# Gated recurrent token mixing and feed-forward block with adaptive modulation

A Trainium2 kernel in raw Bass, and a series of changes to it. Each change is traced through the code, then its result is given.

The kernel runs `attention` and then `feed_forward` over blocks of 512 tokens, with the first and last block peeled and a `Fori` loop between them on every engine. The sync engine loads and stores rows, the vector engine does layer norm, mixing, the scan and gating, the scalar engine does activations and scaled copies, gpsimd forms low parts and, in `attention`, the residual sums, and the tensor engine does transposes and matmuls. The inputs of the projection and feed-forward matmuls are split into a high and a low part and multiplied as three products. Pieces travel through small rings: three slots of `mixed_in`, four of `in_hi` and `in_lo`, and six PSUM banks for projections. Semaphores that count upward over all blocks order each writer against its readers.

## The inputs

The reference program's inputs, by name, type and shape:

~~~text
L0_attn_x: float32 [2, 4096, 512]
L0_attn_x_r: float32 [1, 1, 512]
L0_attn_x_w: float32 [1, 1, 512]
L0_attn_x_k: float32 [1, 1, 512]
L0_attn_x_v: float32 [1, 1, 512]
L0_attn_x_a: float32 [1, 1, 512]
L0_attn_x_g: float32 [1, 1, 512]
L0_attn_W_r: float32 [512, 512]
L0_attn_W_w: float32 [512, 512]
L0_attn_W_k: float32 [512, 512]
L0_attn_W_v: float32 [512, 512]
L0_attn_W_a: float32 [512, 512]
L0_attn_W_g: float32 [512, 512]
L0_attn_W_out: float32 [512, 512]
L0_attn_b_out: float32 [512]
L0_attn_gn_w: float32 [512]
L0_attn_gn_b: float32 [512]
L0_ffn_W1: float32 [512, 2048]
L0_ffn_b1: float32 [2048]
L0_ffn_W2: float32 [2048, 512]
L0_ffn_b2: float32 [512]
L0_c: float32 [2, 512]
L0_wmod: float32 [512, 3072]
~~~

## The kernel

This version passes the check below. Parts that the changes do not touch are left out, as marked.

~~~python
from contextlib import ExitStack
import concourse.bass as bass
from concourse import mybir
from concourse.alu_op_type import AluOpType as ALU
F32 = mybir.dt.float32
F32R = mybir.dt.float32r
ACT = mybir.ActivationFunctionType
P = 128
D = 512
KC = D // P
TOK = 512
SUB = TOK // P
HEADS = 16
GROUP = D // HEADS
GPC = P // GROUP
INTER = 2048
JC = INTER // P
LN_EPS = 1e-5
GN_EPS = 0.00064
GATE_MIN = 0.25
PROJ = ["k", "a", "v", "w", "r", "g"]
NP = len(PROJ)
PIECES = NP * KC
HI_RING = 4
F32_RING = 3
GATE_RING = 3
PROJ_BANKS = 6
AUX = [6, 7]
STEPS = 2 * KC - 1
STAGES = 6
def wait(engine, semaphore, value):
    if not isinstance(value, int) or value > 0:
        engine.wait_ge(semaphore, value)
def split_product(pe, acc, a_hi, a_lo, b_hi, b_lo, first, last):
    pe.matmul(acc, a_hi, b_hi, start=first, stop=False)
    pe.matmul(acc, a_hi, b_lo, start=False, stop=False)
    return pe.matmul(acc, a_lo, b_hi, start=False, stop=last)
def moments_steps(dve, step, steps_before, stats, mean, var_eps, scratch):
    mean_e, mean_o, m2_e, m2_o = (stats[:, :, q] for q in (1, 4, 2, 5))
    diff, m2 = scratch[:, 0, :], scratch[:, 1, :]
    dve.tensor_tensor(diff, mean_e, mean_o, ALU.subtract).then_inc(step, 1)
    dve.scalar_tensor_tensor(m2, m2_e, D * LN_EPS, m2_o, ALU.add, ALU.add).then_inc(step, 1)
    dve.tensor_tensor(mean, mean_e, mean_o, ALU.add).then_inc(step, 1)
    dve.wait_ge(step, steps_before + 3)
    dve.scalar_tensor_tensor(diff, diff, 0.25, diff, ALU.mult, ALU.mult).then_inc(step, 1)
    dve.tensor_scalar(mean, mean, 0.5, None, ALU.mult).then_inc(step, 1)
    dve.wait_ge(step, steps_before + 5)
    dve.scalar_tensor_tensor(var_eps, m2, 1.0 / D, diff, ALU.mult, ALU.add).then_inc(step, 1)
MOMENT_STEPS = 6
def setup_block(nc, tag, wmod, silu_in, bias_row, shift_q, scale_q, gate_q, batches,
                shift, scale, gate, bias, weights):
    wmod_view = wmod.rearrange("(k p) n -> p k n", p=P)
    loads = [wmod_view[:, :, q * D:(q + 1) * D] for q in (scale_q, shift_q, gate_q)]
    n_mod = len(loads)
    loads += [source for source, _, _ in weights]
    with ExitStack() as ctx:
        def sb(name, shape, dt=F32):
            return ctx.enter_context(nc.sbuf_tensor(f"{tag}_{name}", shape, dt))
        def sem(name):
            return ctx.enter_context(nc.semaphore(f"{tag}_{name}"))
        stage = sb("stage", [P, STAGES, KC, D])
        cT = sb("cT", [P, KC, batches])
        sig = sb("sig", [P, KC, batches])
        silu = sb("silu", [P, KC, batches])
        raw = sb("raw", [P, batches, D])
        sign = sb("sign", [P, batches, D])
        size = sb("size", [P, batches, D])
        columns = ctx.enter_context(nc.psum_tensor(f"{tag}_columns", [P, 512], F32))
        rows = ctx.enter_context(nc.psum_tensor(f"{tag}_rows", [P, batches, 512], F32))
# ... lines 70 to 79 left out
        def taken_by_pool(n):
            return n % 3 == 2
# ... lines 82 to 93 left out
        def arrived(engine, n):
            engine.wait_ge(stage_in[n % STAGES], 16 * (n // STAGES + 1))
        with nc.Block() as block:
            @block.sync
            def _(sp):
                sp.dma_start(cT[:], silu_in).then_inc(c_in, 16)
                sp.dma_start(bias, bias_row.partition_broadcast(P)).then_inc(bias_in, 16)
                for n, source in enumerate(loads):
                    stage_free(sp, n)
                    sp.dma_start(stage[:, n % STAGES], source).then_inc(stage_in[n % STAGES], 16)
                sp.wait_ge(bias_in, 16)
            @block.scalar
            def _(act):
                act.wait_ge(c_in, 16)
                act.activation(sig[:], cT[:], ACT.Sigmoid).then_inc(sig_ready, 1)
                for n, (_, hi, _) in enumerate(weights):
                    arrived(act, n_mod + n)
                    act.activation(hi, stage[:, (n_mod + n) % STAGES], ACT.Copy).then_inc(hi_done, 1)
            @block.tensor
            def _(pe):
                pe.wait_ge(silu_ready, 1)
                for n in range(2):
                    arrived(pe, n)
                    for c in range(KC):
                        at = (n * KC + c) * batches
                        for k in range(KC):
                            last = pe.matmul(columns[:, at:at + batches],
                                             stage[:, n, k, c * P:(c + 1) * P], silu[:, k, :],
                                             start=k == 0, stop=k == KC - 1)
                    last.then_inc(mod_done, 1)
                arrived(pe, 2)
                for b in range(batches):
                    for k in range(KC):
                        last = pe.matmul(rows[:, b, :], silu[:, k, b:b + 1].broadcast_to([P, P]),
                                         stage[:, 2, k, :], start=k == 0, stop=k == KC - 1)
                last.then_inc(mod_done, 1)
            @block.vector
            def _(dve):
                dve.wait_ge(sig_ready, 1)
                dve.tensor_tensor(silu[:], cT[:], sig[:], ALU.mult).then_inc(silu_ready, 1)
                dve.wait_ge(mod_done, 3)
                got = columns[:, 0:2 * KC * batches].rearrange("p (n c b) -> p n b c", n=2, c=KC)
                for b in range(batches):
                    dve.tensor_scalar(scale[:, b, :], got[:, 0, b, :], 1.0, None, ALU.add)
                    dve.tensor_copy(shift[:, b, :], got[:, 1, b, :])
                dve.tensor_scalar(raw[:], rows[:], 2.0, None, ALU.mult).then_inc(chain, 1)
                dve.wait_ge(chain, 1)
                dve.tensor_scalar(sign[:], raw[:], 0.0, 0.5, ALU.is_ge, ALU.subtract)\
                   .then_inc(chain, 1)
                dve.scalar_tensor_tensor(size[:], raw[:], -1.0, raw[:], ALU.mult, ALU.max)\
                   .then_inc(chain, 1)
                dve.wait_ge(chain, 3)
                dve.scalar_tensor_tensor(gate, size[:], 2 * GATE_MIN, sign[:], ALU.max, ALU.mult)
                for n, (_, hi, lo) in enumerate(weights):
                    if not taken_by_pool(n):
                        dve.wait_ge(hi_done, n + 1)
                        dve.tensor_tensor(lo, stage[:, (n_mod + n) % STAGES], hi.bitcast(F32),
                                          ALU.subtract).then_inc(lo_dve, 1)
            @block.gpsimd
            def _(pool):
                for n, (_, hi, lo) in enumerate(weights):
                    if taken_by_pool(n):
                        pool.wait_ge(hi_done, n + 1)
                        pool.tensor_tensor(lo, stage[:, (n_mod + n) % STAGES], hi.bitcast(F32),
                                           ALU.subtract).then_inc(lo_pool, 1)
def attention(nc, x, x2, mixes, w_proj, w_out, b_out, gn, cT, wmod, identity, centering,
              group_mean, keep_in, batches, seq):
    tokens = x.shape[0]
    blocks = tokens // TOK
    per_batch = seq // TOK
    x_view = x.rearrange("(n p) d -> n p d", p=P)
    x2_view = x2.rearrange("(n p) d -> n p d", p=P)
    with ExitStack() as ctx:
        def sb(name, shape, dt=F32):
            return ctx.enter_context(nc.sbuf_tensor(name, shape, dt))
        def sem(name):
            return ctx.enter_context(nc.semaphore(name))
        w_hi = sb("w_hi", [P, NP + 1, KC, D], F32R)
        w_lo = sb("w_lo", [P, NP + 1, KC, D], F32R)
        modulation = sb("modulation", [P, batches, 2, KC])
        gate = sb("gate", [P, batches, D])
        bias = sb("bias", [P, D])
        views = [w.rearrange("(k p) n -> p k n", p=P) for w in (*w_proj, w_out)]
        setup_block(nc, "sa", wmod, cT, b_out, 0, 1, 2, batches, modulation[:, :, 0, :],
                    modulation[:, :, 1, :], gate[:],
                    bias[:], [(v, w_hi[:, m], w_lo[:, m]) for m, v in enumerate(views)])
        ident = sb("ident", [P, P])
        center = sb("center", [P, P])
        g_mean = sb("g_mean", [P, GPC])
        mix = sb("mix", [P, PIECES])
        unmix = sb("unmix", [P, PIECES])
        gn_wb = sb("gn_wb", [P, 2, KC])
        keep = sb("keep", [P, blocks + 1])
        current = sb("current", [P, 2, KC])
        keep_now = sb("keep_now", [P, 1])
        half = sb("half", [P, SUB * HEADS])
        state = sb("state", [P, KC])
        xt = sb("xt", [P, SUB, D])
        stats = sb("stats", [P, SUB, 6])
        mean = sb("mean", [P, SUB])
        scratch = sb("scratch", [P, 2, SUB])
        var_eps = sb("var_eps", [P, SUB])
        rstd = sb("rstd", [P, SUB])
        hT = sb("hT", [P, KC, 1 + TOK])
        mixed_in = sb("mixed_in", [P, F32_RING, TOK])
        in_hi = sb("in_hi", [P, HI_RING, TOK], F32R)
        in_lo = sb("in_lo", [P, HI_RING, TOK], F32R)
# ... lines 201 to 209 left out
        ps = ctx.enter_context(nc.psum_tensor("ps", [P, 8, 512], F32))
# ... lines 211 to 249 left out
        def aux(n):
            return ps[:, AUX[n % 2]]
        def proj_bank(n):
            return ps[:, n % PROJ_BANKS]
# ... lines 254 to 258 left out
        def output_done(i, m, o):
            return STEPS * NP * i + STEPS * m + KC + o
        block = ctx.enter_context(nc.Block())
        @block.sync
        def _(sp):
            loads = [(ident, identity), (center, centering), (g_mean, group_mean),
                     (mix, mixes), (gn_wb, gn), (keep, keep_in)]
            for tile, source in loads:
                sp.dma_start(tile[:], source).then_inc(const_in, 16)
            def load_x(b):
                wait(sp, t_done, SUB * b)
                sp.dma_start(xt[:], x_view[bass.ds(SUB * b, SUB)].rearrange("s p d -> p s d"))\
                  .then_inc(x_in, 16)
            def residual(j):
                def load(s):
                    if s >= 2:
                        sp.wait_ge(x2_out[s % 2], 16 * (2 * j + 1))
                    sp.dma_start(res[:, s % 2], x_view[SUB * j + s]).then_inc(res_in[s % 2], 16)
                def store(s):
                    sp.wait_ge(x2_ready, SUB * j + s + 1)
                    sp.dma_start(x2_view[SUB * j + s], res[:, s % 2]).then_inc(x2_out[s % 2], 16)
                load(0)
                load(1)
                for s in range(2, SUB):
                    store(s - 2)
                    load(s)
                store(SUB - 2)
                store(SUB - 1)
            def both_stored(j):
                for s in range(2):
                    sp.wait_ge(x2_out[s], 16 * 2 * (j + 1))
            def body(i, before, after):
                if before:
                    residual(i - 1)
                    both_stored(i - 1)
                if after:
                    load_x(i + 1)
            load_x(0)
            body(0, False, True)
            with sp.Fori(1, blocks - 1) as i:
                body(i, True, True)
            body(blocks - 1, True, False)
            residual(blocks - 1)
            both_stored(blocks - 1)
        @block.tensor
        def _(pe):
            def bank_free(i, n):
                n -= PROJ_BANKS
                if n < 0:
                    n, i = n + PIECES, i - 1
                m, o = divmod(n, KC)
                if PROJ[m] == "v":
                    wait(pe, v_out, KC * i + o + 1)
                else:
                    wait(pe, act_out, (PIECES - KC) * i + n + 1 - (KC if m > 2 else 0))
            def project(i, m, k):
                n = m * KC + k
# ... lines 316 to 326 left out
            def transpose_x(b):
                for s in range(SUB):
                    pe.wait_ge(xn_ready, SUB * b + s + 1)
                    if s < 2 and isinstance(b, int) and b < 2:
                        wait(pe, h_ready, SUB * (b - 1) + s + 3)
                    elif s < 2:
                        pe.wait_ge(out_biased, SUB * (b - 2) + s + 3)
# ... lines 334 to 338 left out
                    last.then_inc(t_done, 1)
            def center_chunk(i, c, after):
                pe.wait_ge(gate_used, 3 * KC * i + 2 * KC + c + 1)
                if c >= 2:
                    pe.wait_ge(centered, KC * i + c - 1)
                elif after:
                    pe.wait_ge(h_ready, SUB * (i + 1) + c + 3)
# ... lines 346 to 349 left out
            def variance(i, c):
                pe.wait_ge(squared, KC * i + c + 1)
                if c == 0:
                    pe.wait_ge(centered, KC * i + KC)
                for s in range(SUB):
                    at = s * HEADS + c * GPC
                    last = pe.matmul(aux(0)[:, at:at + GPC], square[:, c % 2, s * P:(s + 1) * P],
                                     g_mean[:], start=True, stop=True)
                last.then_inc(var_done, 1)
            def widen(j, s):
                pe.wait_ge(wide_set, SUB * j + s + 1)
# ... lines 361 to 368 left out
            def output(j):
                pe.wait_ge(y_lo_set, KC * (j + 1))
                for s in range(SUB):
# ... lines 372 to 380 left out
                    last.then_inc(out_done, 1)
            def body(i, before, after):
                for k in range(KC):
                    project(i, 0, k)
                    if before and k in (1, 2):
                        widen(i - 1, 2 * k - 2)
                        widen(i - 1, 2 * k - 1)
                for k in range(KC):
                    project(i, 1, k)
                if before:
                    output(i - 1)
                for m in (2, 3, 4):
                    for k in range(KC):
                        project(i, m, k)
                if after:
                    transpose_x(i + 1)
                for k in range(KC):
                    project(i, 5, k)
                    if k < 2:
                        center_chunk(i, 2 * k, after)
                        center_chunk(i, 2 * k + 1, after)
                    else:
                        variance(i, 2 * k - 4)
                        variance(i, 2 * k - 3)
# ... lines 405 to 414 left out
        def _(act):
            def scale_prev(b, m, c):
                n = m * KC + c
                if n == 0:
                    act.wait_ge(h_ready, SUB * (b + 1))
                    wait(act, carried, b)
                wait(act, lo_ready, PIECES * b + n + 1 - F32_RING)
                act.activation(mixed_in[:, n % F32_RING], hT[:, c, 0:TOK], ACT.Copy,
                               scale=mix[:, n:n + 1]).then_inc(prev_scaled, 1)
            def out_of_psum(i, m):
                name = PROJ[m]
                func = ACT.Tanh if name == "k" else ACT.Sigmoid
                for o in range(KC):
                    if name == "k":
                        wait(act, y_lo_set, KC * (i - 1) + o + 1)
                        target = u[:, o, :]
                    elif name == "g":
                        wait(act, gated, KC * (i - 1) + o + 1)
                        target = g_sig[:, o, :]
                    else:
                        n = {"a": 0, "w": 1, "r": 2}[name] * KC + o
                        wait(act, gate_used, 3 * KC * i + n + 1 - GATE_RING)
                        target = gates[:, n % GATE_RING]
                    act.wait_ge(proj_step, output_done(i, m, o))
                    act.activation(target, proj_bank(m * KC + o), func,
                                   scale=-1.0 if name == "w" else 1.0).then_inc(act_out, 1)
            def modulated(b):
                wait(act, mix_ready, PIECES * b)
                if not (isinstance(b, int) and b == 0):
                    act.activation(hT[:, :, 0:1], hT[:, :, TOK:TOK + 1], ACT.Copy,
                                   scale=keep_now[:]).then_inc(carried, 1)
                for s in range(SUB):
                    act.wait_ge(t_done, SUB * b + s + 1)
                    if s == SUB - 1:
                        wait(act, carried, b)
                    for c in range(KC):
                        last = act.activation(
                            hT[:, c, 1 + s * P:1 + (s + 1) * P], aux(s + 1)[:, c * P:(c + 1) * P],
                            ACT.Identity, bias=current[:, 0, c:c + 1],
                            scale=current[:, 1, c:c + 1])
                    last.then_inc(h_ready, 1)
            def group_affine(j):
                for c in range(KC):
                    act.wait_ge(normed, SUB * (j + 1))
                    act.activation(u[:, c, :], u[:, c, :], ACT.Identity, bias=gn_wb[:, 1, c:c + 1],
                                   scale=gn_wb[:, 0, c:c + 1]).then_inc(affine, 1)
            def center_out(i, c):
                act.wait_ge(center_done, KC * i + c + 1)
                act.activation(u[:, c, :], aux(c + 1), ACT.Copy).then_inc(centered, 1)
            def body(i, before, after):
                for c in range(KC):
                    scale_prev(i, 1, c)
                if before:
                    group_affine(i - 1)
                out_of_psum(i, 0)
                for m in range(1, NP - 1):
                    for c in range(KC):
                        scale_prev(i, m + 1, c)
                    if PROJ[m] != "v":
                        out_of_psum(i, m)
                if after:
                    modulated(i + 1)
                for c in range(KC):
                    if after:
                        scale_prev(i + 1, 0, c)
                    center_out(i, c)
                out_of_psum(i, NP - 1)
            act.wait_ge(const_in, 6 * 16)
            act.wait_ge(const_set, 3)
            modulated(0)
            for c in range(KC):
                scale_prev(0, 0, c)
            body(0, False, True)
            with act.Fori(1, blocks - 1) as i:
                body(i, True, True)
            body(blocks - 1, True, False)
            group_affine(blocks - 1)
        @block.vector
        def _(dve):
            def layer_norm(b):
                dve.tensor_scalar(current[:], modulation[:, b // per_batch], 1.0, None, ALU.mult)
                dve.tensor_scalar(keep_now[:], keep[:, bass.ds(b, 1)], 1.0, None, ALU.mult)
                dve.wait_ge(x_in, 16 * (b + 1))
                for s in range(SUB):
                    dve.bn_stats(stats[:, s, :], xt[:, s, :]).then_inc(ln_stats, 1)
                dve.wait_ge(ln_stats, SUB * (b + 1))
                moments_steps(dve, ln_step, MOMENT_STEPS * b, stats, mean[:], var_eps[:], scratch)
                dve.wait_ge(ln_rstd, b + 1)
                for s in range(SUB):
                    dve.tensor_scalar(xt[:, s, :], xt[:, s, :], mean[:, s:s + 1],
                                      rstd[:, s:s + 1], ALU.subtract, ALU.mult)\
                       .then_inc(xn_ready, 1)
            def mix_piece(b, m, c):
                n = m * KC + c
                made = mixed_in[:, n % F32_RING]
                dve.wait_ge(prev_scaled, PIECES * b + n + 1)
                dve.scalar_tensor_tensor(made, hT[:, c, 1:1 + TOK], unmix[:, n:n + 1], made,
                                         ALU.mult, ALU.add).then_inc(mix_ready, 1)
                dve.wait_ge(mix_ready, PIECES * b + n + 1)
                wait(dve, proj_step, input_used(b, n - HI_RING) if n >= HI_RING or
                     not isinstance(b, int) or b > 0 else 0)
                dve.tensor_copy(in_hi[:, n % HI_RING], made).then_inc(hi_ready, 1)
            def use_a(i, c):
                dve.wait_ge(act_out, 5 * KC * i + KC + c + 1)
                dve.tensor_tensor(u[:, c, :], u[:, c, :], gates[:, c % GATE_RING], ALU.mult)\
                   .then_inc(gate_used, 1)
            def use_v(i, c):
                dve.wait_ge(proj_step, output_done(i, 2, c))
                dve.wait_ge(gate_used, 3 * KC * i + c + 1)
                dve.tensor_tensor(u[:, c, :], u[:, c, :], proj_bank(2 * KC + c), ALU.mult)\
                   .then_inc(v_out, 1)
            def scan(i, c):
                dve.wait_ge(act_out, 5 * KC * i + 2 * KC + c + 1)
                dve.wait_ge(v_out, KC * i + c + 1)
                wait(dve, state_kept, KC * (i - 1) + c + 1)
                dve.tensor_tensor_scan(u[:, c, :], gates[:, (KC + c) % GATE_RING], u[:, c, :],
                                       state[:, c:c + 1], ALU.mult, ALU.add)\
                   .then_inc(gate_used, 1)
            def keep_state(i, c):
                dve.wait_ge(gate_used, 3 * KC * i + KC + c + 1)
                dve.tensor_scalar(state[:, c:c + 1], u[:, c, TOK - 1:TOK],
                                  keep[:, bass.ds(i + 1, 1)], None, ALU.mult)\
                   .then_inc(state_kept, 1)
            def use_r(i, c):
                dve.wait_ge(act_out, 5 * KC * i + 3 * KC + c + 1)
                dve.wait_ge(state_kept, KC * i + c + 1)
                dve.tensor_tensor(u[:, c, :], u[:, c, :], gates[:, (2 * KC + c) % GATE_RING],
                                  ALU.mult).then_inc(gate_used, 1)
            def group_variance(j):
                dve.wait_ge(var_done, KC * (j + 1))
                dve.tensor_scalar(g_var[:], aux(0)[:, 0:SUB * HEADS], GN_EPS, None, ALU.add)\
                   .then_inc(g_var_set, 1)
# ... lines 547 to 554 left out
            def normalise(j, s):
                dve.wait_ge(wide_done, SUB * j + s + 1)
                part = u[:, :, s * P:(s + 1) * P]
                dve.tensor_tensor(part, part, aux(s + 1).rearrange("p (c t) -> p c t", c=KC),
                                  ALU.mult).then_inc(normed, 1)
            def gate_y(j, c):
                dve.wait_ge(affine, KC * j + c + 1)
# ... lines 562 to 565 left out
            def scale_output(j, s):
                slot = scaled[:, s % 2]
                dve.wait_ge(out_done, SUB * j + s + 1)
                if s >= 2:
                    dve.wait_ge(x2_ready, SUB * j + s - 1)
                dve.tensor_tensor(slot, aux(s + 1), bias[:], ALU.add).then_inc(out_biased, 1)
                dve.wait_ge(out_biased, SUB * j + s + 1)
                dve.tensor_tensor(slot, slot, gate[:, j // per_batch, :], ALU.mult)\
                   .then_inc(out_scaled, 1)
            def body(i, before, after):
                j = i - 1
                if before:
                    group_variance(j)
                    wide(j, 0)
                    wide(j, 1)
                mix_piece(i, 1, 0)
                mix_piece(i, 1, 1)
                if before:
                    normalise(j, 0)
                    wide(j, 2)
                    normalise(j, 1)
                    wide(j, 3)
                mix_piece(i, 1, 2)
                if before:
                    normalise(j, 2)
                    normalise(j, 3)
                    for c in range(KC):
                        gate_y(j, c)
                mix_piece(i, 1, 3)
                for c in range(KC):
                    mix_piece(i, 2, c)
                for c in range(KC):
                    use_a(i, c)
                if before:
                    for s in range(SUB):
                        scale_output(j, s)
                for c in range(KC):
                    mix_piece(i, 3, c)
                for c in range(KC):
                    use_v(i, c)
                for c in range(KC):
                    mix_piece(i, 4, c)
                for c in range(KC):
                    scan(i, c)
                    keep_state(i, c)
                if after:
                    layer_norm(i + 1)
                for c in range(KC):
                    mix_piece(i, 5, c)
                for c in range(KC):
                    use_r(i, c)
                if after:
                    for c in range(KC):
                        mix_piece(i + 1, 0, c)
            dve.wait_ge(const_in, 6 * 16)
            dve.wait_ge(const_set, 3)
            dve.tensor_scalar(unmix[:], mix[:], -1.0, 1.0, ALU.mult, ALU.add).then_inc(unmix_set, 1)
            dve.wait_ge(unmix_set, 1)
            layer_norm(0)
            for c in range(KC):
                mix_piece(0, 0, c)
            body(0, False, True)
            with dve.Fori(1, blocks - 1) as i:
                body(i, True, True)
# ... lines 630 to 639 left out
        def _(pool):
# ... lines 641 to 650 left out
            def group_rstd(j):
                pool.wait_ge(g_var_set, j + 1)
                pool.tensor_tensor(g_rstd[:], g_var[:], half[:], ALU.pow)\
                    .then_inc(g_rstd_set, 1)
            def square_chunk(i, c):
                pool.wait_ge(centered, KC * i + c + 1)
                wait(pool, var_done, KC * i + c - 1)
                pool.tensor_tensor(square[:, c % 2], u[:, c, :], u[:, c, :], ALU.mult)\
                    .then_inc(squared, 1)
            def y_lo_chunk(j, c):
                pool.wait_ge(y_hi_set, KC * j + c + 1)
                pool.tensor_tensor(y_lo[:, c, :], u[:, c, :], y_hi[:, c, :].bitcast(F32),
                                   ALU.subtract).then_inc(y_lo_set, 1)
            def residual(j, s):
                pool.wait_ge(out_scaled, SUB * j + s + 1)
                pool.wait_ge(res_in[s % 2], 16 * (2 * j + s // 2 + 1))
                pool.tensor_tensor(res[:, s % 2], scaled[:, s % 2], res[:, s % 2], ALU.add)\
                    .then_inc(x2_ready, 1)
            def body(i, before, after):
                if before:
                    group_rstd(i - 1)
                for c in range(KC - 1):
                    lo_piece(i, 1, c)
                if before:
                    for c in range(KC):
                        y_lo_chunk(i - 1, c)
                lo_piece(i, 1, KC - 1)
                for c in range(KC):
                    lo_piece(i, 2, c)
                if before:
                    for s in range(SUB):
                        residual(i - 1, s)
                for m in (3, 4):
                    for c in range(KC):
                        lo_piece(i, m, c)
                if after:
                    layer_norm_rstd(i + 1)
                for c in range(KC):
                    lo_piece(i, 5, c)
                for c in range(KC):
                    if after:
                        lo_piece(i + 1, 0, c)
                    square_chunk(i, c)
# ... lines 694 to 709 left out
def feed_forward(nc, x2, out, w1, w2, b1_in, b2, cT, wmod, identity, batches, seq):
    tokens = x2.shape[0]
    blocks = tokens // TOK
    per_batch = seq // TOK
    x2_view = x2.rearrange("(n p) d -> n p d", p=P)
    out_view = out.rearrange("(n p) d -> n p d", p=P)
    F2_STEPS = JC + SUB - 1
    with ExitStack() as ctx:
        def sb(name, shape, dt=F32):
            return ctx.enter_context(nc.sbuf_tensor(name, shape, dt))
        def sem(name):
            return ctx.enter_context(nc.semaphore(name))
        w1_hi = sb("w1_hi", [P, KC, INTER], F32R)
        w1_lo = sb("w1_lo", [P, KC, INTER], F32R)
        w2_hi = sb("w2_hi", [P, JC, D], F32R)
        w2_lo = sb("w2_lo", [P, JC, D], F32R)
        modulation = sb("f_modulation", [P, batches, 2, KC])
        gate = sb("f_gate", [P, batches, D])
        bias = sb("f_bias", [P, D])
        w1_view = w1.rearrange("(k p) n -> p k n", p=P)
        w2_view = w2.rearrange("(j p) n -> p j n", p=P)
        weights = [(w1_view[:, :, q * D:(q + 1) * D], w1_hi[:, :, q * D:(q + 1) * D],
                    w1_lo[:, :, q * D:(q + 1) * D]) for q in range(INTER // D)]
        weights += [(w2_view[:, q:q + KC, :], w2_hi[:, q:q + KC, :], w2_lo[:, q:q + KC, :])
                    for q in range(0, JC, KC)]
        setup_block(nc, "sf", wmod, cT, b2, 3, 4, 5, batches, modulation[:, :, 0, :],
                    modulation[:, :, 1, :], gate[:],
                    bias[:], weights)
        ident = sb("f_ident", [P, P])
        b1 = sb("b1", [P, JC])
        current = sb("f_current", [P, 2, KC])
        half = sb("f_half", [P, SUB])
        xt = sb("x2t", [P, 2, SUB, D])
        stats = sb("f_stats", [P, SUB, 6])
        mean = sb("f_mean", [P, SUB])
        scratch = sb("f_scratch", [P, 2, SUB])
        var_eps = sb("f_var_eps", [P, SUB])
        rstd = sb("f_rstd", [P, SUB])
        xn = sb("xn", [P, SUB, D])
        hT = sb("h2T", [P, KC, TOK])
        h_hi = sb("h_hi", [P, KC, TOK], F32R)
        h_lo = sb("h_lo", [P, KC, TOK], F32R)
        hid = sb("hid", [P, 2, TOK])
# ... lines 753 to 755 left out
        ps = ctx.enter_context(nc.psum_tensor("f_ps", [P, 8, 512], F32))
# ... lines 757 to 780 left out
        def sum_done(i, s):
            return F2_STEPS * i + JC + s
        up_bank = [ps[:, 0], ps[:, 1]]
        t_bank = [ps[:, 2], ps[:, 3]]
        sums = [ps[:, 4 + s] for s in range(SUB)]
        block = ctx.enter_context(nc.Block())
        @block.sync
        def _(sp):
            sp.dma_start(ident[:], identity).then_inc(const_in, 16)
            sp.dma_start(b1[:], b1_in).then_inc(const_in, 16)
            def load(b):
                wait(sp, stored, 16 * (b - 1))
                wait(sp, xn_ready, SUB * b)
                sp.dma_start(xt[:, b % 2], x2_view[bass.ds(SUB * b, SUB)].rearrange("s p d -> p s d"))\
                  .then_inc(x2_in, 16)
            def store(b):
                sp.wait_ge(out_ready, SUB * (b + 1))
                sp.dma_start(out_view[bass.ds(SUB * b, SUB)].rearrange("s p d -> p s d"), xt[:, b % 2])\
                  .then_inc(stored, 16)
            load(0)
            load(1)
            store(0)
            with sp.Fori(1, blocks - 1) as i:
                load(i + 1)
                store(i)
            store(blocks - 1)
            sp.wait_ge(stored, 16 * blocks)
        @block.tensor
        def _(pe):
            def transpose_x(b, s):
                pe.wait_ge(xn_ready, SUB * b + s + 1)
                wait(pe, h_ready, SUB * b + s - 1)
                for c in range(KC):
                    last = pe.transpose(t_bank[s % 2][:, c * P:(c + 1) * P],
                                        xn[:, s, c * P:(c + 1) * P], ident[:])
                last.then_inc(t_done, 1)
            def up(i, j):
                wait(pe, relu_done, JC * i + j - 1)
                cols = slice(j * P, (j + 1) * P)
                for k in range(KC):
                    if j == 0:
                        pe.wait_ge(h_lo_set, KC * i + k + 1)
                    last = split_product(pe, up_bank[j % 2], w1_hi[:, k, cols], w1_lo[:, k, cols],
                                         h_hi[:, k, :], h_lo[:, k, :], k == 0, k == KC - 1)
                last.then_inc(up_done, 1)
            def down(i, j):
                pe.wait_ge(hid_lo_set, JC * i + j + 1)
                for s in range(SUB):
                    if j == 0:
                        wait(pe, sum_biased, SUB * (i - 1) + s + 1)
                    rows = slice(s * P, (s + 1) * P)
                    last = split_product(pe, sums[s], hid_hi[:, j % 2, rows],
                                         hid_lo[:, j % 2, rows], w2_hi[:, j, :], w2_lo[:, j, :],
                                         j == 0, j == JC - 1)
                    if j == JC - 1 or s == SUB - 1:
                        last.then_inc(down_step, 1)
            def body(i, after):
                for j in range(JC):
                    up(i, j)
                    if after and JC // 2 <= j < JC // 2 + SUB:
                        transpose_x(i + 1, j - JC // 2)
                    if j >= 2:
                        down(i, j - 2)
                down(i, JC - 2)
                down(i, JC - 1)
            pe.wait_ge(const_in, 32)
            for s in range(SUB):
                transpose_x(0, s)
            body(0, True)
            with pe.Fori(1, blocks - 1) as i:
                body(i, True)
            body(blocks - 1, False)
        @block.scalar
        def _(act):
            def modulated(b, s):
                act.wait_ge(t_done, SUB * b + s + 1)
                if s == 0:
                    wait(act, h_lo_set, KC * b)
                for c in range(KC):
                    last = act.activation(
                        hT[:, c, s * P:(s + 1) * P], t_bank[s % 2][:, c * P:(c + 1) * P],
                        ACT.Identity, bias=current[:, 0, c:c + 1],
                        scale=current[:, 1, c:c + 1])
                last.then_inc(h_ready, 1)
            def relu(i, j):
                wait(act, hid_lo_set, JC * i + j - 1)
                act.wait_ge(up_done, JC * i + j + 1)
                act.activation(hid[:, j % 2], up_bank[j % 2], ACT.Relu, bias=b1[:, j:j + 1])\
                   .then_inc(relu_done, 1)
            def body(i, after):
                for j in range(JC):
                    relu(i, j)
                    if after and JC // 2 <= j < JC // 2 + SUB:
                        modulated(i + 1, j - JC // 2)
            act.wait_ge(const_in, 32)
            for s in range(SUB):
                modulated(0, s)
            body(0, True)
            with act.Fori(1, blocks - 1) as i:
                body(i, True)
            body(blocks - 1, False)
        @block.vector
        def _(dve):
            def layer_norm_stats(b):
                dve.tensor_scalar(current[:], modulation[:, b // per_batch], 1.0, None, ALU.mult)
                dve.wait_ge(x2_in, 16 * (b + 1))
                for s in range(SUB):
                    dve.bn_stats(stats[:, s, :], xt[:, b % 2, s, :]).then_inc(ln_stats, 1)
                dve.wait_ge(ln_stats, SUB * (b + 1))
                moments_steps(dve, ln_step, MOMENT_STEPS * b, stats, mean[:], var_eps[:], scratch)
            def layer_norm(b):
                dve.wait_ge(ln_rstd, b + 1)
                wait(dve, t_done, SUB * b)
                for s in range(SUB):
                    dve.tensor_scalar(xn[:, s, :], xt[:, b % 2, s, :], mean[:, s:s + 1],
                                      rstd[:, s:s + 1], ALU.subtract, ALU.mult)\
                       .then_inc(xn_ready, 1)
            def split_h(b):
                dve.wait_ge(h_ready, SUB * (b + 1))
                wait(dve, up_done, JC * b)
                for c in range(KC):
                    dve.tensor_copy(h_hi[:, c, :], hT[:, c, :]).then_inc(h_hi_set, 1)
                    dve.wait_ge(h_hi_set, KC * b + c + 1)
                    dve.tensor_tensor(h_lo[:, c, :], hT[:, c, :], h_hi[:, c, :].bitcast(F32),
                                      ALU.subtract).then_inc(h_lo_set, 1)
            def hidden_hi(i, j):
                dve.wait_ge(relu_done, JC * i + j + 1)
                wait(dve, down_step, chunk_used(i, j - 2) if j >= 2 or not isinstance(i, int)
                     or i > 0 else 0)
                dve.tensor_copy(hid_hi[:, j % 2], hid[:, j % 2]).then_inc(hid_hi_set, 1)
            def sums_out(i):
                for s in range(SUB):
                    slot = scaled[:, s % 2]
                    dve.wait_ge(down_step, sum_done(i, s))
                    if s >= 2:
                        dve.wait_ge(out_ready, SUB * i + s - 1)
                    dve.tensor_tensor(slot, sums[s], bias[:], ALU.add).then_inc(sum_biased, 1)
                    dve.wait_ge(sum_biased, SUB * i + s + 1)
                    dve.tensor_tensor(slot, slot, gate[:, i // per_batch, :], ALU.mult)\
                       .then_inc(sum_scaled, 1)
                    dve.wait_ge(sum_scaled, SUB * i + s + 1)
                    part = xt[:, i % 2, s, :]
                    dve.tensor_tensor(part, part, slot, ALU.add).then_inc(out_ready, 1)
            def body(i, after):
                for j in range(JC):
                    hidden_hi(i, j)
                    if after and j == 3:
                        layer_norm_stats(i + 1)
                    if after and j == 4:
                        layer_norm(i + 1)
                if after:
                    split_h(i + 1)
                sums_out(i)
            layer_norm_stats(0)
            layer_norm(0)
            split_h(0)
            body(0, True)
            with dve.Fori(1, blocks - 1) as i:
                body(i, True)
            body(blocks - 1, False)
        @block.gpsimd
        def _(pool):
            def layer_norm_rstd(b):
                pool.wait_ge(ln_step, MOMENT_STEPS * (b + 1))
                pool.tensor_tensor(rstd[:], var_eps[:], half[:], ALU.pow).then_inc(ln_rstd, 1)
            def hidden_lo(i, j):
                pool.wait_ge(hid_hi_set, JC * i + j + 1)
                pool.tensor_tensor(hid_lo[:, j % 2], hid[:, j % 2], hid_hi[:, j % 2].bitcast(F32),
                                   ALU.subtract).then_inc(hid_lo_set, 1)
            def body(i, after):
                for j in range(JC):
                    hidden_lo(i, j)
                    if after and j == 3:
                        layer_norm_rstd(i + 1)
            pool.memset(half[:], -0.5).then_inc(half_set, 1)
            pool.wait_ge(half_set, 1)
            layer_norm_rstd(0)
            body(0, True)
            with pool.Fori(1, blocks - 1) as i:
                body(i, True)
            body(blocks - 1, False)
def build(nc, a):
    batches, seq, _ = a["x"].shape
    flat = "b t d -> (b t) d"
    x2 = nc.dram_tensor("x2", (batches * seq, D), F32).ap()
# ... lines 966 to 970 left out
def kernel(**inputs):
# ... lines 972 to 974 left out
    def attn(name):
        return np.asarray(inputs[f"L0_attn_{name}"])
    def by_chunk(vector):
        return vector.reshape(-1, P).T
# ... lines 979 to 999 left out
    aps = {n: nc.dram_tensor(f"in_{n}", v.shape, F32, kind="ExternalInput").ap()
           for n, v in arrays.items()}
    aps["out"] = nc.dram_tensor("out", x.shape, F32, kind="ExternalOutput").ap()
# ... lines 1003 to 1006 left out
~~~

## The check

Each version is built for the chip and then run in the instruction-level simulator with its race detector on. The run must end, and the outputs must be finite and agree with the reference within bounds. A version can fail by a data race (a PSUM bank conflict among them), a semaphore race, a deadlock, NaN or inf, wrong values, a read of memory that it has not written, or a refusal by the build. The simulator fills memory that was never written with NaN and refuses most reads of bytes that still belong to an earlier tile.

## Change 1, to the kernel above

~~~diff
--- before.py
+++ after.py
@@ -442,7 +442,7 @@
                 wait(act, mix_ready, PIECES * b)
                 if not (isinstance(b, int) and b == 0):
                     act.activation(hT[:, :, 0:1], hT[:, :, TOK:TOK + 1], ACT.Copy,
-                                   scale=keep_now[:]).then_inc(carried, 1)
+                                   scale=keep[:, bass.ds(b, 1)]).then_inc(carried, 1)
                 for s in range(SUB):
                     act.wait_ge(t_done, SUB * b + s + 1)
                     if s == SUB - 1:
~~~

In `modulated`, the scalar engine's `ACT.Copy` that carries column `TOK` of `hT` into column 0 now takes its scale from `keep[:, bass.ds(b, 1)]` instead of `keep_now[:]`. Two things are to be checked: whether `activation` reads the right column of `keep` when `b` is a loop register, and whether the load of `keep` is ordered before that read by the scalar engine's wait on `const_in`.

`bass.ds(b, 1)` is a slice of length one that starts at `b`, so the operand is a `[P, 1]` column, one scale per partition. `b` is the integer 1 when `body(0, False, True)` calls `modulated(i + 1)`, and it is `i + 1` with `i` from 1 to `blocks - 2` inside `act.Fori(1, blocks - 1)`. The columns read are therefore 1 to `blocks - 1`, in a tile of `blocks + 1` columns. `layer_norm(b)` fills `keep_now` from this same slice times 1.0, so the scale keeps its value.

The sync engine issues six constant loads, `keep` the last, and each adds 16 to `const_in`, 96 in all. The scalar engine passes `act.wait_ge(const_in, 6 * 16)` before `modulated(0)`, and 96 is reached only when all six have landed. The loads stand outside the sync loop, so `keep` is not rewritten later.

The carry from column `TOK` still waits for `mix_ready` at `PIECES * b`, and `keep_now` is left as a write without this reader.

Verdict: it passes the check.

Result: the version passed the check.

## Change 2, on top of change 1

~~~diff
--- before.py
+++ after.py
@@ -170,12 +170,12 @@
             return ctx.enter_context(nc.semaphore(name))
         w_hi = sb("w_hi", [P, NP + 1, KC, D], F32R)
         w_lo = sb("w_lo", [P, NP + 1, KC, D], F32R)
-        modulation = sb("modulation", [P, batches, 2, KC])
+        shift = sb("shift", [P, batches, KC])
+        scale = sb("scale", [P, batches, KC])
         gate = sb("gate", [P, batches, D])
         bias = sb("bias", [P, D])
         views = [w.rearrange("(k p) n -> p k n", p=P) for w in (*w_proj, w_out)]
-        setup_block(nc, "sa", wmod, cT, b_out, 0, 1, 2, batches, modulation[:, :, 0, :],
-                    modulation[:, :, 1, :], gate[:],
+        setup_block(nc, "sa", wmod, cT, b_out, 0, 1, 2, batches, shift[:], scale[:], gate[:],
                     bias[:], [(v, w_hi[:, m], w_lo[:, m]) for m, v in enumerate(views)])
         ident = sb("ident", [P, P])
         center = sb("center", [P, P])
@@ -184,8 +184,6 @@
         unmix = sb("unmix", [P, PIECES])
         gn_wb = sb("gn_wb", [P, 2, KC])
         keep = sb("keep", [P, blocks + 1])
-        current = sb("current", [P, 2, KC])
-        keep_now = sb("keep_now", [P, 1])
         half = sb("half", [P, SUB * HEADS])
         state = sb("state", [P, KC])
         xt = sb("xt", [P, SUB, D])
@@ -284,22 +282,19 @@
                     load(s)
                 store(SUB - 2)
                 store(SUB - 1)
-            def both_stored(j):
                 for s in range(2):
                     sp.wait_ge(x2_out[s], 16 * 2 * (j + 1))
             def body(i, before, after):
+                if after:
+                    load_x(i + 1)
                 if before:
                     residual(i - 1)
-                    both_stored(i - 1)
-                if after:
-                    load_x(i + 1)
             load_x(0)
             body(0, False, True)
             with sp.Fori(1, blocks - 1) as i:
                 body(i, True, True)
             body(blocks - 1, True, False)
             residual(blocks - 1)
-            both_stored(blocks - 1)
         @block.tensor
         def _(pe):
             def bank_free(i, n):
@@ -450,8 +445,8 @@
                     for c in range(KC):
                         last = act.activation(
                             hT[:, c, 1 + s * P:1 + (s + 1) * P], aux(s + 1)[:, c * P:(c + 1) * P],
-                            ACT.Identity, bias=current[:, 0, c:c + 1],
-                            scale=current[:, 1, c:c + 1])
+                            ACT.Identity, bias=shift[:, b // per_batch, c:c + 1],
+                            scale=scale[:, b // per_batch, c:c + 1])
                     last.then_inc(h_ready, 1)
             def group_affine(j):
                 for c in range(KC):
@@ -492,8 +487,6 @@
         @block.vector
         def _(dve):
             def layer_norm(b):
-                dve.tensor_scalar(current[:], modulation[:, b // per_batch], 1.0, None, ALU.mult)
-                dve.tensor_scalar(keep_now[:], keep[:, bass.ds(b, 1)], 1.0, None, ALU.mult)
                 dve.wait_ge(x_in, 16 * (b + 1))
                 for s in range(SUB):
                     dve.bn_stats(stats[:, s, :], xt[:, s, :]).then_inc(ln_stats, 1)
@@ -723,7 +716,8 @@
         w1_lo = sb("w1_lo", [P, KC, INTER], F32R)
         w2_hi = sb("w2_hi", [P, JC, D], F32R)
         w2_lo = sb("w2_lo", [P, JC, D], F32R)
-        modulation = sb("f_modulation", [P, batches, 2, KC])
+        shift = sb("f_shift", [P, batches, KC])
+        scale = sb("f_scale", [P, batches, KC])
         gate = sb("f_gate", [P, batches, D])
         bias = sb("f_bias", [P, D])
         w1_view = w1.rearrange("(k p) n -> p k n", p=P)
@@ -732,12 +726,10 @@
                     w1_lo[:, :, q * D:(q + 1) * D]) for q in range(INTER // D)]
         weights += [(w2_view[:, q:q + KC, :], w2_hi[:, q:q + KC, :], w2_lo[:, q:q + KC, :])
                     for q in range(0, JC, KC)]
-        setup_block(nc, "sf", wmod, cT, b2, 3, 4, 5, batches, modulation[:, :, 0, :],
-                    modulation[:, :, 1, :], gate[:],
+        setup_block(nc, "sf", wmod, cT, b2, 3, 4, 5, batches, shift[:], scale[:], gate[:],
                     bias[:], weights)
         ident = sb("f_ident", [P, P])
         b1 = sb("b1", [P, JC])
-        current = sb("f_current", [P, 2, KC])
         half = sb("f_half", [P, SUB])
         xt = sb("x2t", [P, 2, SUB, D])
         stats = sb("f_stats", [P, SUB, 6])
@@ -790,7 +782,6 @@
             sp.dma_start(b1[:], b1_in).then_inc(const_in, 16)
             def load(b):
                 wait(sp, stored, 16 * (b - 1))
-                wait(sp, xn_ready, SUB * b)
                 sp.dma_start(xt[:, b % 2], x2_view[bass.ds(SUB * b, SUB)].rearrange("s p d -> p s d"))\
                   .then_inc(x2_in, 16)
             def store(b):
@@ -859,8 +850,8 @@
                 for c in range(KC):
                     last = act.activation(
                         hT[:, c, s * P:(s + 1) * P], t_bank[s % 2][:, c * P:(c + 1) * P],
-                        ACT.Identity, bias=current[:, 0, c:c + 1],
-                        scale=current[:, 1, c:c + 1])
+                        ACT.Identity, bias=shift[:, b // per_batch, c:c + 1],
+                        scale=scale[:, b // per_batch, c:c + 1])
                 last.then_inc(h_ready, 1)
             def relu(i, j):
                 wait(act, hid_lo_set, JC * i + j - 1)
@@ -882,7 +873,6 @@
         @block.vector
         def _(dve):
             def layer_norm_stats(b):
-                dve.tensor_scalar(current[:], modulation[:, b // per_batch], 1.0, None, ALU.mult)
                 dve.wait_ge(x2_in, 16 * (b + 1))
                 for s in range(SUB):
                     dve.bn_stats(stats[:, s, :], xt[:, b % 2, s, :]).then_inc(ln_stats, 1)
~~~

Separate `shift` and `scale` buffers, read directly by `modulated`, replace `modulation` and `current`; `load_x` moves first, `residual` absorbs `both_stored`, and `feed_forward`'s `load` drops its `xn_ready` wait. Two things are to be checked: whether `x2_in` at `16 * (b + 1)` proves that load `b` has landed, and whether `setup_block`'s vector writes of `shift` and `scale` are ordered before the scalar engine's reads.

`load(0)` and `load(1)` of `feed_forward` stand next to each other on the sync engine. Their `stored` arguments are -16 and 0, and `wait` emits nothing for either. With the `xn_ready` line gone, both loads are in flight together, and both add 16 to `x2_in`. `layer_norm_stats(0)` waits for `x2_in` at 16. The Trainium skill's DMA page says that a transfer's SDMA engines finish independently and each posts its own +1. Eight engines that have finished both loads give 16 while the other eight have finished neither. The count does not prove that load 0 has landed, and `bn_stats` can read rows of `xt[:, 0]` that are not there; a chip is exposed to this as well.

From `b` = 2 on, `stored` at `16 * (b - 1)` lies behind `sums_out(b - 2)`, which follows `layer_norm_stats(b - 1)`, so only the first pair overlaps.

`shift` and `scale` are written by the vector engine in `setup_block`, ahead of `dve.wait_ge(chain, 1)` in its in-order queue. The scalar reads wait for `t_done`, which follows `xn_ready` from that queue. This place holds.

Verdict: it fails with a semaphore race.

Result: the version failed with a semaphore race.

~~~text
SemaphoreRace: DVE (I-5702) waits for semaphore $173 x2_in >= 16, which can be met by SP (I-3935) (incremented it to 16) and also by SP (I-3936) (incremented it to 32): on hardware the wait may pass after either.
~~~

## Change 3, to the kernel above

~~~diff
--- before.py
+++ after.py
@@ -603,17 +603,20 @@
                     mix_piece(i, 3, c)
                 for c in range(KC):
                     use_v(i, c)
-                for c in range(KC):
+                mix_piece(i, 3, KC - 1)
+                if after:
+                    layer_norm(i + 1)
+                for c in range(KC - 1):
                     mix_piece(i, 4, c)
                 for c in range(KC):
                     scan(i, c)
                     keep_state(i, c)
-                if after:
-                    layer_norm(i + 1)
-                for c in range(KC):
+                mix_piece(i, 4, KC - 1)
+                for c in range(KC - 1):
                     mix_piece(i, 5, c)
                 for c in range(KC):
                     use_r(i, c)
+                mix_piece(i, 5, KC - 1)
                 if after:
                     for c in range(KC):
                         mix_piece(i + 1, 0, c)
~~~

On the vector engine, `layer_norm(i + 1)` moves ahead of the `mix_piece(i, 4, c)` loop, and calls for chunk `KC - 1` of inputs 3, 4 and 5 are placed after `use_v`, `scan` and `use_r`. Two things are to be checked: whether gpsimd can reach `layer_norm_rstd(i + 1)` while `layer_norm` waits on `ln_rstd`, and whether `mix_piece` runs exactly once per piece.

gpsimd's body runs `for m in (3, 4):` over `lo_piece(i, m, c)`, eight calls, before `layer_norm_rstd(i + 1)`. The vector engine now stops at `dve.wait_ge(ln_rstd, b + 1)` inside `layer_norm(i + 1)` before its first `mix_piece(i, 4, c)`. The low parts of input 4 need pieces that are mixed after that wait, so gpsimd cannot reach the instruction that would end it. This circle closes at input 4, after gpsimd has come to input 3.

The untouched loop mixes all four chunks of input 3, and the added `mix_piece(i, 3, KC - 1)` mixes the last one again: `n` = 15, slot 15 % 3 = 0. In block 0 the second call waits for `prev_scaled` at 16 and, after its write, for `mix_ready` at 16, both met already.

It rewrites `made` in place while `lo_piece(0, 3, 3)` takes the same slot. `scale_prev` for `n` = 15 waited for `lo_ready` at 13, which covers pieces 0 to 12 only. Neither order of this write and gpsimd's read of `mixed_in` is enforced, and the race is met before the circle.

Verdict: it fails with a data race.

Result: the version failed with a data race.

~~~text
RaceCondition: Single-core race (core 0)
READ(mixed_in) without proper synchronization with prior op WRITE(mixed_in) which is DVE instruction #72, but this READ is only synchronized with DVE instructions through #67.
Prior Instruction I-2558 : DVE TensorScalarPtr wait:S[prev_scaled]>=16 out=[dt.float32@mixed_in_set:[[1536, 128], [1, 512]]] in=[dt.float32@hT_set+1540:[[2052, 128], [1, 512]], dt.float32@unmix_set+15:[[24, 128], [1, 1]], dt.float32@mixed_in_set:[[1536, 128], [1, 512]]] op0=AluOpType.mult reverse0=False op1=AluOpType.add reverse1=False apply_transpose=False is_tensor_scalar_addr=False is_scalar_tensor_tensor=True is_tensor_tensor_scan=False negate_second_output=False  update:S[mix_ready]++1
[cut]
~~~

## Change 4, to the kernel above

~~~diff
--- before.py
+++ after.py
@@ -596,10 +596,11 @@
                     mix_piece(i, 2, c)
                 for c in range(KC):
                     use_a(i, c)
+                mix_piece(i, 2, KC - 1)
                 if before:
                     for s in range(SUB):
                         scale_output(j, s)
-                for c in range(KC):
+                for c in range(KC - 1):
                     mix_piece(i, 3, c)
                 for c in range(KC):
                     use_v(i, c)
~~~

On the vector engine, a call `mix_piece(i, 2, KC - 1)` is placed between `use_a` and `scale_output`, and the loop over `mix_piece(i, 3, c)` now runs over `range(KC - 1)`. Two things are to be checked: whether `mix_piece(i, 3, KC - 1)` is issued before anything consumes that piece, and whether piece `(2, KC - 1)` is mixed in `mixed_in` and counted in `mix_ready` exactly once.

The loop over `mix_piece(i, 3, c)` now covers chunks 0 to 2, and the vector body holds no other call for chunk 3 of input 3. The scalar engine still calls `scale_prev` for it, gpsimd `lo_piece(i, 3, c)`, and the tensor engine `project(i, 3, k)`. That piece is consumed without having been mixed. The fault lies behind the added call, which the vector engine reaches first.

The loop above `use_a` already mixes all four chunks of input 2, so the added call repeats `n` = 11, in slot 11 % 3 = 2 of `mixed_in`. In block 0 its wait for `prev_scaled` at 12 was met by the first call, and it writes `made` in place again, adding the `unmix` term a second time.

gpsimd's `lo_piece(0, 2, 3)` works on that slot. `scale_prev` for `n` = 11 waited for `lo_ready` at 12 - 3 = 9, pieces 0 to 8; the `act_out` count in `use_a` rests on input 1's projection, pieces 4 to 7. Piece 11's read is covered by neither, so the second write to `mixed_in` races with it.

Verdict: it fails with a data race.

Result: the version failed with a data race.

~~~text
RaceCondition: Single-core race (core 0)
WRITE(mixed_in) without proper synchronization with prior op READ(mixed_in) which is Pool instruction #23, but this WRITE is only synchronized with Pool instructions through #20.
Prior Instruction I-3429 :  PL TensorTensor wait:S[hi_ready]>=12 out=[dt.float32r@in_lo_set+1536:[[2048, 128], [1, 512]]] in=[dt.float32@mixed_in_set+1024:[[1536, 128], [1, 512]], dt.float32@in_hi_set+1536:[[2048, 128], [1, 512]]] op=AluOpType.subtract  update:S[lo_ready]++1
[cut]
~~~
